# Transformer block: causal multi-head attention followed by a gated GELU feed-forward layer

A Trainium2 kernel in raw Bass, and a series of changes to it. Each change is traced through the code, then its result is given.

The kernel loops over batches `b` and four head sets `s`, and the `pe` stream spreads each set's work over sixteen places. `pe` fills a ring of three V banks (row maxima, projections, transposes), a ring of three A banks (scores, first FFN product), `pv_bank` and `ffn_bank`; `dve` drains the V ring, while `act` drains the A ring with exponentials and GELU. DMAs issued from `sp`, `pool` and `act` build the stacked operands `q_stack` and `k_stack`. Counting semaphores order everything across engines: `v_filled` and `v_freed` for the V ring, `e_filled` and `e_freed` for scores, `g_filled`, `g_freed` and `ffn2_done` for the FFN. Within `pe`, matmuls start and complete in program order, as the Trainium skill states in "TensorE: Matmul & The Clock Gate".

## The inputs

The reference program's inputs, by name, type and shape:

~~~text
L0_attn_x: float32 [4, 512, 128]
L0_attn_w_attn: float32 [128, 384]
L0_attn_b_attn: float32 [384]
L0_attn_w_proj: float32 [128, 128]
L0_attn_b_proj: float32 [128]
L0_ffn_gate_w: float32 [8, 128]
L0_ffn_gate_b: float32 [8]
L0_ffn_rms_w: float32 [8]
L0_ffn_w1: float32 [8, 128, 256]
L0_ffn_b1: float32 [8, 256]
L0_ffn_w2: float32 [8, 256, 128]
L0_ffn_b2: float32 [8, 128]
~~~

## The kernel

This version passes the check below. Parts that the changes do not touch are left out, as marked.

~~~python
from contextlib import ExitStack
from concourse import mybir
ALU = mybir.AluOpType
ACT = mybir.ActivationFunctionType
AX = mybir.AxisListType
F32 = mybir.dt.float32
F32R = mybir.dt.float32r
BF16 = mybir.dt.bfloat16
I32 = mybir.dt.int32
P = 128
QUADS = 4
QR = P // QUADS
TERMS = 3
MASKED = -3.0e38
MASKED_SCORE = -1.0e30
EPS_LN = 1e-5
EPS_F32 = 1.1920929e-07
EPS_GATE = 1e-6
RSQRT_GUESS = 0x5F3759DF
V_BANKS, A_BANKS = 3, 3
KINDS = 3
ROW_D, ROW_Q, CONST_TERM = 16, 4, 3
ALIBI_D, MAX_D = 4, 6
MAX_ROWS = MAX_D * ROW_D + CONST_TERM
C_IDENT, C_MASK, C_KEY, C_QUERY, C_QUAD = 0, 128, 640, 1152, 1156
PLACES = 16
EARLY_PLAN = {
    "max": (-1, 0, 2, 3, 4, 5, 6, 8, 8, 9, 11, 11), "take_max": (12,),
    "exp": (4, 4, 5, 6, 8, 8, 9, 11, 11, 13, 14, 14), "pv": (11, 15), "pv_last": (0,),
}
LATER_PLAN = {
    "max": (-1, -1, 2, 3, 4, 5, 6, 7, 8, 9, 10, 11), "take_max": (13,),
    "exp": (4, 5, 6, 7, 8, 9, 10, 10, 12, 13, 14, 15), "pv": (12, 15), "pv_last": (0,),
}
STAGES = {
    "y_low": (2, 14, 0), "y_high": (0, 4, 1), "y_norm": (0, 5, 1), "attention": (0, 7, 1),
    "z_norm": (0, 13, 1), "z": (0, 15, 1), "logits": (2, 4, 1), "route": (2, 13, 1), "gates": (3, 13, 1),
    "ffn": (1, 14, 2), "x_stats": (0, 15, -1), "x_norm": (1, 7, -1), "x": (1, 10, -1), "k": (1, 12, -1),
    "q": (1, 15, -1), "v": (1, 14, -1), "b2": (2, 15, 0),
}
SCALAR_STAGES = {
    "k_high": (1, 7, -1), "q_high": (1, 11, -1), "gates": (3, 1, 1),
}
TILES = (5, 1, 5, 5)
LAST_TILES = (2, 2, 4)
FFN1_AT = (1, 1, 2, 2, 4)
FFN2_AT = (4, 7, 9, 11, 14)
FFN_TAIL_AT, LOGITS_TAIL_AT = 4, 8
SPLIT_TILES, SPLIT_RING, FFN2_LAG = 14, 4, 3
def due(stages, b, s, k, batches):
    return [(name, b - behind) for name, (step, place, behind) in stages.items()
            if (s, k) == (step, place) and 0 <= b - behind < batches]
def block_kernel(nc, x, w_attn, w_proj, w1, w2, columns, rows, consts, out):
    B, T, C = x.shape
    H = 16
    D = C // H
    NT = w2.shape[1]
    E = (columns.shape[1] - NT - 2) // 2
    TB = T // P
    SETS = H // QUADS
    UNITS = KINDS * QUADS
    HB = 6
    Q_LOADS = 16 * TERMS
    K_LOADS = 16 * 2
    K_LOW_LOADS = 16
    assert C == P and T == 512 and D == 8 and NT == 16
    MAX_BLOCKS = [[3], [2, 0], [1]]
    KEY_BLOCKS = [[0], [1, 3], [2]]
    KIND_AT = [0, 512, 1024]
    PCOLS = 1280
    with ExitStack() as ctx:
        def sb(name, shape, dt=F32):
            return ctx.enter_context(nc.sbuf_tensor(name, shape, dt))
        def bank(name):
            return ctx.enter_context(nc.psum_tensor(name, [P, 512], F32))
        def sem(name):
            return ctx.enter_context(nc.semaphore(name))
# ... lines 78 to 111 left out
        q_hi = sb("q_hi", [P, T], F32R)
        q_lo = sb("q_lo", [P, T], F32R)
        k_hi = sb("k_hi", [P, T], F32R)
        k_lo = sb("k_lo", [P, T], F32R)
        q_stack = [sb(f"q_stack{i}", [P, SETS, T], F32R) for i in range(2)]
        k_stack = sb("k_stack", [P, SETS, QUADS, T], F32R)
        w2_hi = k_stack[:, 0, :, :].rearrange("p q t -> p (q t)")
        w2_lo = k_stack[:, 1, :, :].rearrange("p q t -> p (q t)")
        hidden_hi = k_stack[:, 2, :, :]
        hidden_lo = k_stack[:, 3, :, :]
        v_ones = [sb(f"v_ones{i}", [P, TB, SETS, QUADS, QR]) for i in range(2)]
        row_max = sb("row_max", [P, 2, TB * QUADS])
        unused = sb("unused", [P, V_BANKS, T], BF16)
        m_hi = sb("m_hi", [TB * QUADS, P], F32R)
        m_lo = sb("m_lo", [TB * QUADS, P], F32R)
        probs = sb("probs", [P, 2, QUADS, PCOLS])
        y_raw = sb("y_raw", [P, 2, T])
        rden = sb("rden", [P, 2, TB * QUADS, 2])
        y_norm = sb("y_norm", [P, TB * C])
        yT = sb("yT", [P, T])
# ... lines 132 to 167 left out
        q_loaded = sem("q_loaded")
        k_loaded = [[sem(f"k_loaded{half}{q}") for q in range(QUADS)] for half in range(2)]
        k_low_loaded = [[sem(f"k_low_loaded{half}{q}") for q in range(QUADS)] for half in range(2)]
        m_loaded = sem("m_loaded")
        stored = sem("stored")
        wa_split = sem("wa_split")
        w1_split = sem("w1_split")
        w2_split = sem("w2_split")
        hidden_split = sem("hidden_split")
        v_const = sem("v_const")
        zeros_set = sem("zeros_set")
        mask_ready = sem("mask_ready")
        q_const = sem("q_const")
        k_const = sem("k_const")
        v_filled = sem("v_filled")
        v_freed = sem("v_freed")
        e_filled = sem("e_filled")
# ... lines 185 to 220 left out
        def q_count(b):
            return Q_LOADS * b + 16 * max(0, b - 2)
        def next_set(b, s):
            return (b, s + 1) if s < SETS - 1 else (b + 1, 0)
        def plan(n):
            return EARLY_PLAN if n <= SETS else LATER_PLAN
        def planned(b, s, k, what):
            return [unit for unit, place in enumerate(plan(SETS * b + s)[what]) if place == k]
        def maxima_due(n, k):
            units = []
            for ahead in (1, 2):
                for unit, place in enumerate(plan(n + ahead - 1)["max"]):
                    at = place if (n + ahead) % SETS else max(place, 0)
                    if at == k - PLACES * (ahead - 1) and n + ahead < SETS * B:
                        units.append(((n + ahead) // SETS, (n + ahead) % SETS, unit))
            return units
# ... lines 237 to 243 left out
        def send_k(queue, part, half, g, q, loaded):
            rows = QR * q + half * QR // 2
            queue.dma_start(k_stack[ROW_Q * q + g::ROW_D, 2 * half:2 * half + 2, q, :].bitcast(F32),
                            part[rows:rows + QR // 2, :].bitcast(F32)).then_inc(loaded, 16)
        def inverse_sqrt(engine, settle, y, src, scale, eps, v, t, fused=False):
            settle(engine.tensor_scalar(v, src, scale, eps, ALU.mult, ALU.add))
            settle(engine.tensor_scalar(y.bitcast(I32), v.bitcast(I32), -0.5, float(RSQRT_GUESS), ALU.mult, ALU.add))
# ... lines 251 to 262 left out
        def _(sp):
# ... lines 264 to 271 left out
            def load_q(b):
                if b >= 2:
                    sp.wait_ge(e_filled, UNITS * SETS * (b - 1))
                    sp.dma_start(q_stack[b % 2][MAX_ROWS:MAX_ROWS + 2 * ROW_D - CONST_TERM:ROW_Q, :, :].bitcast(F32),
                                 zeros[0:2 * QUADS * SETS, :]).then_inc(q_loaded, 16)
                if b < 2:
                    sp.wait_ge(q_const, SETS * (b + 1))
                for g, part in ((0, 0), (1, 0), (2, 1)):
                    sp.wait_ge(q_split, 2 * b + part + 1)
                    sp.dma_start(q_stack[b % 2][g::ROW_Q, :, :].bitcast(F32),
                                 (q_hi, q_lo)[part][:].bitcast(F32)).then_inc(q_loaded, 16)
            def load_k(b, half, quads=range(QUADS)):
                if b == 0:
                    sp.wait_ge(k_const, QUADS * (half + 1))
                else:
                    sp.wait_ge(e_filled, UNITS * (SETS * (b - 1) + 2 * half + 2))
                sp.wait_ge(k_split, 2 * b + 1)
                for q in quads:
# ... lines 290 to 296 left out
            def store(b):
                sp.wait_ge(result_ready, b + 1)
                sp.dma_start(out_view[b], result[:]).then_inc(stored, 16)
# ... lines 300 to 310 left out
            sp.dma_start(w_proj_sb[:], w_proj).then_inc(wp_loaded, 16)
            sp.dma_start(w2_sb[:], w2).then_inc(w2_loaded, 16)
            load_residual(0)
            load_x(1)
# ... lines 315 to 333 left out
        def _(pool):
            def split(src, hi, lo, done, step):
                pool.tensor_copy(hi, src).then_inc(done, 1)
                pool.wait_ge(done, step + 1)
                pool.tensor_tensor(lo, src, hi.bitcast(F32), ALU.subtract).then_inc(done, 1)
            def split_low(b, part):
                full, hi, lo, parts, loads, count = (
# ... lines 341 to 343 left out
                if b >= 1:
                    for loaded in loads:
                        pool.wait_ge(loaded, count)
                pool.tensor_tensor(lo[:], full[:], hi[:].bitcast(F32), ALU.subtract).then_inc(parts, 1)
            def set_ones(tile, e):
                slots = tile[:].rearrange("p n (s e) q i -> p (n s) e q i", e=2)[:, :, e, :, :]
                pool.memset(slots[:, :, :, 16 + 8 * e:24 + 8 * e], 1.0).then_inc(v_const, 1)
            def load_k_low(b, half):
                if b == 0:
                    pool.wait_ge(k_const, QUADS * (half + 1))
                else:
                    pool.wait_ge(e_filled, UNITS * (SETS * (b - 1) + 2 * half + 2))
                pool.wait_ge(k_split, 2 * b + 2)
                for q in range(QUADS):
                    send_k(pool, k_lo, half, 1, q, k_low_loaded[half][q])
            steps = [0]
            def settle(ins):
                steps[0] += 1
                ins.then_inc(pool_step, 1)
                pool.wait_ge(pool_step, steps[0])
# ... lines 364 to 371 left out
            def norm_logits(b):
                pool.wait_ge(square_ready, b + 1)
                inverse_sqrt(pool, settle, inverse_rms[:], mean_square[:], 1.0 / E, EPS_F32, var[:, 0, :], var[:, 1, :])
                settle(pool.tensor_tensor(lg2[:], lg[:], inverse_rms[:].unsqueeze(2).to_broadcast([P, TB, E]), ALU.mult))
                pool.tensor_tensor(lg[:], lg2[:], rms_rows.unsqueeze(1).to_broadcast([P, TB, E]),
                                   ALU.mult).then_inc(logits_normed, 1)
# ... lines 378 to 397 left out
            def residual(b):
                pool.wait_ge(xres_loaded, 16 * (b + 1))
                if b >= 1:
                    pool.wait_ge(x2_ready, b)
                pool.tensor_tensor(xb_res[:], x_res[:], b_proj_rows.unsqueeze(1).to_broadcast([P, TB, C]),
                                   ALU.add).then_inc(xb_ready, 1)
            for b in range(B):
                for s in range(SETS):
# ... lines 406 to 416 left out
                    if b == 0 and s == 0:
                        pool.wait_ge(w1_loaded, 16)
                        split(w1_sb[:], w1_hi[:], w1_lo[:], w1_split, 0)
                        pool.wait_ge(rows_loaded, 32)
                        split(gate_sb, gate_parts[:, 0:E], gate_parts[:, E:2 * E], w1_split, 2)
                    if s == 2:
                        residual(b)
            pool.wait_ge(e_filled, UNITS * SETS * B)
            pool.wait_ge(w2_loaded, 16)
            split(w2_sb[:].rearrange("p n c -> p (n c)"), w2_hi, w2_lo, w2_split, 0)
            norm_logits(B - 1)
        @block.scalar
        def _(act):
            uses = [0]
            def a_bank():
                uses[0] += 1
                return a_ring[(uses[0] - 1) % A_BANKS]
            def exp_unit(b, s, kind, q):
                n = SETS * b + s
                unit = UNITS * n + QUADS * kind + q
                act.wait_ge(e_filled, unit + 1)
                if n >= 2 and kind == 0 and q == 0:
                    act.wait_ge(pv_done, n - 1)
                cols = 128 * sum(TB - j for j in KEY_BLOCKS[kind])
                act.activation(probs[:, n % 2, q, KIND_AT[kind]:KIND_AT[kind] + cols],
                               a_bank()[:, 0:cols], ACT.Exp).then_inc(e_freed, 1)
            def evacuate_pv(b, half):
                act.wait_ge(pv_done, SETS * b + 2 * half + 2)
                if b >= 1:
                    act.wait_ge(y_norm_ready, 2 * (b - 1) + half + 1)
                act.activation(y_raw[:, half, :], pv_bank[:], ACT.Copy).then_inc(pv_evacuated, 1)
            def gelu_tile(b, m):
                n = NT * b + m
                act.wait_ge(g_filled, n + 1)
                if b == 0 and m == 0:
                    act.wait_ge(rows_loaded, 32)
                    act.wait_ge(w1_split, 2)
                if n >= HB:
                    act.wait_ge(ffn2_done, n - HB + 1)
                act.activation(hidden[:, n % HB, :], a_bank()[:], ACT.Gelu,
                               bias=b1_cols[:, m:m + 1]).then_inc(g_freed, 1)
            def evacuate_ffn(b):
                act.wait_ge(ffn2_done, NT * (b + 1))
                if b == 0:
                    act.wait_ge(b2_ready, 1)
                else:
                    act.wait_ge(result_ready, b)
                act.activation(ffn_T[:], ffn_bank[:], ACT.Identity, bias=b2_sum[:, 0:1]).then_inc(ffn_evacuated, 1)
            def gate_exponentials(b):
                act.wait_ge(gate_in, b + 1)
                act.activation(lge[:], lg2[:], ACT.Exp, scale=2.0).then_inc(gate_exp, 1)
            def split_high(b, part):
                full, hi, ready, parts, loads, count = (
                    (k_full, k_hi, k_ready, k_split, k_loaded[0] + k_loaded[1], K_LOADS * b),
                    (q_full, q_hi, q_ready, q_split, [q_loaded], q_count(b)))[part]
                act.wait_ge(ready, b + 1)
                if b >= 1:
                    for loaded in loads:
                        act.wait_ge(loaded, count)
                act.activation(hi[:], full[:], ACT.Copy).then_inc(parts, 1)
            def q_constants(i):
                for s in range(SETS):
                    act.activation(q_stack[i][:, s, :], zeros[:], ACT.Identity,
                                   bias=cst[:, C_QUERY + s:C_QUERY + s + 1]).then_inc(q_const, 1)
            def k_constants(half):
                for q in range(QUADS):
                    act.activation(k_stack[:, 2 * half:2 * half + 2, q, :],
                                   cst[:, C_KEY:C_KEY + T].unsqueeze(1).to_broadcast([P, 2, T]),
                                   ACT.Copy, scale=cst[:, C_QUAD + q:C_QUAD + q + 1]).then_inc(k_const, 1)
            act.wait_ge(zeros_set, 1)
            act.activation(lge[:], zeros[:, 0:TB * E].rearrange("p (n e) -> p n e", n=TB), ACT.Exp)
            act.wait_ge(cst_loaded, 16)
            k_constants(0)
            q_constants(0)
            split_high(0, 0)
            split_high(0, 1)
            act.wait_ge(k_const, QUADS)
            act.wait_ge(k_split, 1)
            for q in (1, 2):
                for g in (0, 2):
# ... lines 497 to 499 left out
            for b in range(B):
                for s in range(SETS):
# ... lines 502 to 507 left out
                        gelu_tile(fb, m)
                    if s == 0 and b >= 1 and not tiles:
                        evacuate_pv(b - 1, 1)
                    if s == 2:
                        evacuate_pv(b, 0)
                    for unit in range(UNITS):
                        exp_unit(b, s, unit // QUADS, unit % QUADS)
                        for stage, of in due(SCALAR_STAGES, b, s, unit, B):
                            if stage == "gates":
                                gate_exponentials(of)
                            if stage == "k_high" and of >= 1:
                                split_high(of, 0)
                            if stage == "q_high" and of >= 1:
                                split_high(of, 1)
            evacuate_pv(B - 1, 1)
# ... lines 523 to 532 left out
        def _(pe):
            uses = [0]
            a_uses = []
            def v_bank():
                n = uses[0]
                uses[0] += 1
                if n >= V_BANKS:
                    pe.wait_ge(v_freed, n - V_BANKS + 1)
                return v_ring[n % V_BANKS]
            def a_bank(freed, count):
                n = len(a_uses)
                a_uses.append((freed, count))
                if n >= A_BANKS:
                    pe.wait_ge(*a_uses[n - A_BANKS])
                return a_ring[n % A_BANKS]
            def split_product(dst, lhs, rhs):
                pe.matmul(dst, lhs[0], rhs[0], start=True, stop=False)
                pe.matmul(dst, lhs[0], rhs[1], start=False, stop=False)
                return pe.matmul(dst, lhs[1], rhs[0], start=False, stop=True)
            def idle_products(count):
                for _ in range(count):
                    pe.matmul(ffn_bank[:], unused[:, 0, 0:P], unused[:, 0, :], start=True, stop=True)
            def transpose_x(b):
                pe.wait_ge(xn_ready, b + 1)
                if b == 0:
                    pe.wait_ge(ident_set, 1)
                dst = v_bank()
                for n in range(TB):
                    last = pe.transpose(dst[:, n * P:(n + 1) * P], xn[:, n, :], ident)
                last.then_inc(v_filled, 1)
            def project_qk(b, part):
                pe.wait_ge(xT_ready, b + 1)
                if b == 0:
                    pe.wait_ge(wa_split, 2)
                cols = slice(part * C, (part + 1) * C)
                dst = v_bank()
                split_product(dst[:], (w_attn_hi[:, cols], w_attn_lo[:, cols]),
                              (xT_hi[:], xT_lo[:])).then_inc(v_filled, 1)
            def project_v(b):
                cols = slice(2 * C, 3 * C)
                dst = v_bank()
                for n in range(TB):
                    tok = slice(n * P, (n + 1) * P)
                    last = split_product(dst[:, tok], (xT_hi[:, tok], xT_lo[:, tok]),
                                         (w_attn_hi[:, cols], w_attn_lo[:, cols]))
                last.then_inc(v_filled, 1)
            def max_unit(b, s, k):
                if k == 0 and b < 2 and s == 0:
                    pe.wait_ge(q_const, SETS * (b + 1))
                if k == 0 and b == 0 and s % 2 == 0:
                    pe.wait_ge(k_const, QUADS * (s // 2 + 1))
                if k == 0:
                    pe.wait_ge(q_loaded, q_count(b + 1))
                q, kind = k // KINDS, k % KINDS
                if kind == 0 and s % 2 == 0:
                    pe.wait_ge(k_loaded[s // 2][q], K_LOADS * (b + 1))
                    pe.wait_ge(k_low_loaded[s // 2][q], K_LOW_LOADS * (b + 1))
                dst = v_bank()
                at = 0
                for n in MAX_BLOCKS[kind]:
                    last = pe.matmul(dst[:, at:at + P * (n + 1)], q_stack[b % 2][:, s, n * P:(n + 1) * P],
                                     k_stack[:, s, q, 0:P * (n + 1)], start=True, stop=True)
                    at += P * (n + 1)
                last.then_inc(v_filled, 1)
            def transpose_max(b, s):
                n = SETS * b + s
                pe.wait_ge(max_ready, n + 1)
                dst = v_bank()
                pe.transpose(dst[0:TB * QUADS, 0:P], row_max[:, n % 2, :], ident).then_inc(v_filled, 1)
            def exp_unit(b, s, k):
                n = SETS * b + s
                kind, q = k // QUADS, k % QUADS
                if n == 0 and k == 0:
                    pe.wait_ge(mask_ready, 2)
                if k == 0:
                    pe.wait_ge(m_loaded, 32 * (n + 1))
                dst = a_bank(e_freed, UNITS * n + k + 1)
                at = 0
                for j in KEY_BLOCKS[kind]:
                    pe.matmul(dst[:, at:at + P * (TB - j)], k_stack[:, s, q, j * P:(j + 1) * P],
                              q_stack[b % 2][:, s, j * P:T], start=(at == 0), stop=False, skip_group_check=True)
                    at += P * (TB - j)
                blocks = len(KEY_BLOCKS[kind])
                diagonal = dst[:].rearrange("p (a t) -> p a t", t=P)[:, 0::3, :][:, 0:blocks, :]
                pe.matmul(diagonal, ident_bf[:], score_mask[:].unsqueeze(1).to_broadcast([P, blocks, P]),
                          start=False, stop=True, skip_group_check=True).then_inc(e_filled, 1)
            def pv(b, s, kind):
                n = SETS * b + s
                pe.wait_ge(e_freed, UNITS * n + QUADS * (kind + 1))
                if kind == 0 and s == 0:
                    pe.wait_ge(v_ready, b + 1)
                    if b == 0:
                        pe.wait_ge(v_const, 2)
                    if b == 1:
                        pe.wait_ge(v_const, 4)
                if kind == 0 and s % 2 == 0 and n >= 2:
                    pe.wait_ge(pv_evacuated, n // 2)
                at = KIND_AT[kind]
                for j in KEY_BLOCKS[kind]:
                    cols = P * (TB - j)
                    for q in range(QUADS):
                        last = pe.matmul(pv_bank[QR * q:QR * (q + 1), j * P:T], v_ones[b % 2][:, j, s, q, :],
                                         probs[:, n % 2, q, at:at + cols],
                                         start=(s % 2 == 0 and j == 0), stop=(s % 2 == 1 and j == 2),
                                         tile_position=(0, QR * q), skip_group_check=True)
                    at += cols
                if kind == KINDS - 1:
                    last.then_inc(pv_done, 1)
            def transpose_y(b, half):
                pe.wait_ge(pv_evacuated, 2 * b + half + 1)
                dst = v_bank()
                for n in range(TB):
                    last = pe.transpose(dst[:, n * P:(n + 1) * P], y_raw[:, half, n * P:(n + 1) * P], ident)
                last.then_inc(v_filled, 1)
            def transpose_y_norm(b):
                pe.wait_ge(y_norm_ready, 2 * (b + 1))
                dst = v_bank()
                for n in range(TB):
                    last = pe.transpose(dst[:, n * P:(n + 1) * P], y_norm[:, n * P:(n + 1) * P], ident)
                last.then_inc(v_filled, 1)
            def project_y(b):
                pe.wait_ge(yT_ready, b + 1)
# ... lines 655 to 657 left out
                for n in range(TB):
                    last = pe.matmul(dst[:, n * P:(n + 1) * P], yT[:, n * P:(n + 1) * P], w_proj_sb[:],
                                     start=True, stop=True)
                last.then_inc(v_filled, 1)
            def transpose_z(b):
                pe.wait_ge(z_ready, b + 1)
                dst = v_bank()
                for n in range(TB):
                    last = pe.transpose(dst[:, n * P:(n + 1) * P], z[:, n, :], ident)
                last.then_inc(v_filled, 1)
            def logits(b):
                pe.wait_ge(zT_ready, b + 1)
                if b == 0:
                    pe.wait_ge(w1_split, 4)
                dst = v_bank()
                for n in range(TB):
                    tok = slice(n * P, (n + 1) * P)
                    sums = dst[:, 2 * n * E:2 * (n + 1) * E]
                    pe.matmul(sums, zT_hi[:, tok], gate_parts[:], start=True, stop=False)
                    last = pe.matmul(sums, zT_lo[:, tok], gate_parts[:], start=False, stop=True)
                last.then_inc(v_filled, 1)
            def ffn1(b, m):
                n = NT * b + m
                if m == 0:
                    pe.wait_ge(zT_ready, b + 1)
                dst = a_bank(g_freed, n + 1)
                cols = slice(m * P, (m + 1) * P)
                split_product(dst[:], (w1_hi[:, cols], w1_lo[:, cols]), (zT_hi[:], zT_lo[:])).then_inc(g_filled, 1)
            def ffn2(b, m):
                n = NT * b + m
                pe.wait_ge(g_freed, n + 1)
                if b == 0 and m == 0:
                    pe.wait_ge(w2_loaded, 16)
                if b >= 1 and m == 0:
                    pe.wait_ge(ffn_evacuated, b)
                pe.matmul(ffn_bank[:], w2_sb[:, m, :], hidden[:, n % HB, :], start=(m == 0),
                          stop=(m == NT - 1)).then_inc(ffn2_done, 1)
            def ffn2_tail(m):
                b = B - 1
                if m >= SPLIT_TILES:
                    ffn2(b, m)
                    return
                if m == 0:
                    pe.wait_ge(w2_split, 2)
                    pe.wait_ge(ffn_evacuated, b)
                pe.wait_ge(hidden_split, m + 1)
                cols, i = slice(m * C, (m + 1) * C), m % SPLIT_RING
                pe.matmul(ffn_bank[:], w2_hi[:, cols], hidden_hi[:, i, :], start=(m == 0), stop=False)
                pe.matmul(ffn_bank[:], w2_hi[:, cols], hidden_lo[:, i, :], start=False, stop=False)
                pe.matmul(ffn_bank[:], w2_lo[:, cols], hidden_hi[:, i, :], start=False,
                          stop=False).then_inc(ffn2_done, 1)
            def transpose_ffn(b):
                pe.wait_ge(ffn_evacuated, b + 1)
                dst = v_bank()
                for n in range(TB):
                    last = pe.transpose(dst[:, n * P:(n + 1) * P], ffn_T[:, n * P:(n + 1) * P], ident)
                last.then_inc(v_filled, 1)
            def side(b, s, k):
                for stage, of in due(STAGES, b, s, k, B):
                    if stage == "y_low":
                        transpose_y(of, 0)
                    if stage == "y_high":
                        transpose_y(of, 1)
                    if stage == "y_norm":
                        transpose_y_norm(of)
                    if stage == "attention":
                        project_y(of)
                    if stage == "z":
                        transpose_z(of)
                    if stage == "logits":
                        logits(of)
                    if stage == "ffn":
                        transpose_ffn(of)
                    if stage == "x":
                        transpose_x(of)
                    if stage == "q":
                        project_qk(of, 0)
                    if stage == "k":
                        project_qk(of, 1)
                    if stage == "v":
                        project_v(of)
                fb, tiles = chunk(b, s)
                for m, at in zip(tiles, FFN1_AT):
                    if k == at:
                        ffn1(fb, m)
                for m, at in zip(tiles, FFN2_AT):
                    if k == at:
                        ffn2(fb, m)
            pe.wait_ge(warm_set, 1)
            idle_products(18)
            transpose_x(0)
            idle_products(3)
            project_qk(0, 1)
            project_qk(0, 0)
            project_v(0)
            idle_products(12)
            for k in range(UNITS):
                max_unit(0, 0, k)
            transpose_max(0, 0)
            for k in range(PLACES):
                for unit in maxima_due(-1, k):
                    if unit[1] == 1:
                        max_unit(*unit)
            for b in range(B):
                for s in range(SETS):
                    n = SETS * b + s
                    for k in range(PLACES):
                        side(b, s, k)
                        for unit in maxima_due(SETS * b + s, k):
                            max_unit(*unit)
                        if planned(b, s, k, "take_max") and next_set(b, s)[0] < B:
                            transpose_max(*next_set(b, s))
# ... lines 770 to 777 left out
            for i, m in enumerate(tiles):
# ... lines 779 to 784 left out
                    transpose_y_norm(B - 1)
                if i == 3:
                    project_y(B - 1)
            ffn2(B - 2, NT - 2)
            transpose_z(B - 1)
            ffn2(B - 2, NT - 1)
            for m in range(NT + FFN2_LAG):
                if m < NT:
                    ffn1(B - 1, m)
                if m == FFN_TAIL_AT:
                    transpose_ffn(B - 2)
                if m >= FFN2_LAG:
                    ffn2_tail(m - FFN2_LAG)
                if m == LOGITS_TAIL_AT:
                    logits(B - 1)
            transpose_ffn(B - 1)
        @block.vector
        def _(dve):
            uses = [0]
            steps = [0]
            def v_bank():
                uses[0] += 1
                dve.wait_ge(v_filled, uses[0])
                return v_ring[(uses[0] - 1) % V_BANKS]
            def settle(ins):
                steps[0] += 1
                ins.then_inc(dve_step, 1)
                dve.wait_ge(dve_step, steps[0])
            def split(src, hi, lo, freed, ready):
                settle(dve.tensor_copy(hi, src))
                settle(dve.tensor_tensor(lo, src, hi.bitcast(F32), ALU.subtract))
                dve.sem_inc(freed, 1)
                dve.sem_inc(ready, 1)
# ... lines 818 to 829 left out
            def take_x(b):
                dve.wait_ge(x_loaded, 16 * (b + 1))
                if b >= 1:
                    dve.wait_ge(xn_ready, b)
                statistics(x_in, stats1, mv1, x_stats_ready)
            def root_x():
                dve.wait_ge(x_stats_ready, 1)
                inverse_sqrt(dve, settle, rstd1[:], mv1[:, :, 1], 1.0, EPS_LN, rt[:, 0, :], rt[:, 1, :], fused=True)
                dve.sem_inc(x_rstd_ready, 1)
            def root_z(b):
                dve.wait_ge(z_stats_ready, b + 1)
                inverse_sqrt(dve, settle, rstd2[:], mv2[:, :, 1], 1.0, EPS_LN, rt[:, 0, :], rt[:, 1, :], fused=True)
                dve.sem_inc(z_rstd_ready, 1)
            def normalise_x(b):
                dve.wait_ge(x_stats_ready, b + 1)
                dve.wait_ge(x_rstd_ready, b + 1)
                if b >= 1:
                    dve.wait_ge(xT_ready, b)
                normalise(x_in, mv1, rstd1, xn, xn_ready)
            def normalise_z(b):
                dve.wait_ge(z_stats_ready, b + 1)
                dve.wait_ge(z_rstd_ready, b + 1)
                normalise(x2[b % 2], mv2, rstd2, z, z_ready)
# ... lines 853 to 864 left out
            def split_q_low():
                dve.wait_ge(q_split, 1)
                dve.tensor_tensor(q_lo[:], q_full[:], q_hi[:].bitcast(F32), ALU.subtract).then_inc(q_split, 1)
            def take_k(b):
                bank_ = v_bank()
                if b == 0:
                    dve.wait_ge(rows_loaded, 32)
                else:
                    dve.wait_ge(k_split, 2 * b)
                settle(dve.tensor_scalar(k_full[:], bank_[:], bk, None, ALU.add))
                dve.sem_inc(v_freed, 1)
                dve.sem_inc(k_ready, 1)
            def take_v(b):
                bank_ = v_bank()
                if b < 2:
                    dve.wait_ge(v_const, 2 * (b + 1))
                else:
                    dve.wait_ge(pv_done, SETS * (b - 1))
                for s in range(SETS):
                    at = 8 * (s % 2)
                    src = bank_[:].rearrange("p (n q s i) -> p n q s i", n=TB, q=QUADS, s=SETS)[:, :, :, s, :]
                    bias = bv_rows.rearrange("p (a q s i) -> p a q s i", a=1, q=QUADS, s=SETS)[:, :, :, s, :]
                    ins = dve.tensor_tensor(v_ones[b % 2][:, :, s, :, at:at + D], src,
                                            bias.to_broadcast([P, TB, QUADS, D]), ALU.add)
                settle(ins)
                dve.sem_inc(v_freed, 1)
                dve.sem_inc(v_ready, 1)
            def max_unit(b, s, k):
                n = SETS * b + s
                q, kind = k // KINDS, k % KINDS
                bank_ = v_bank()
                at = 0
                for t in MAX_BLOCKS[kind]:
                    cols = P * (t + 1)
                    ins = dve.tensor_tensor_reduce(unused[:, (uses[0] - 1) % V_BANKS, at:at + cols],
                                                   bank_[:, at:at + cols],
                                                   cst[:, C_MASK + T - cols:C_MASK + T], 1.0, MASKED,
                                                   ALU.add, ALU.max,
                                                   row_max[:, n % 2, q * TB + t:q * TB + t + 1])
                    at += cols
                ins.then_inc(v_freed, 1)
                if k == UNITS - 1:
                    dve.wait_ge(v_freed, uses[0])
                    dve.sem_inc(max_ready, 1)
            def take_max(b, s):
                n = SETS * b + s
                bank_ = v_bank()
                if n >= 1:
                    dve.wait_ge(m_loaded, 32 * n)
                src = bank_[0:TB * QUADS, 0:P]
                settle(dve.tensor_scalar(m_hi[:], src, -1.0, None, ALU.mult))
                settle(dve.scalar_tensor_tensor(out=m_lo[:], in0=src, scalar=-1.0, in1=m_hi[:].bitcast(F32),
                                                op0=ALU.mult, op1=ALU.subtract))
                dve.sem_inc(v_freed, 1)
                dve.sem_inc(m_ready, 1)
# ... lines 920 to 940 left out
            def take_zT(b):
                bank_ = v_bank()
                if b >= 1:
                    dve.wait_ge(g_filled, NT * b)
                split(bank_[:], zT_hi[:], zT_lo[:], v_freed, zT_ready)
            def take_logits(b):
                bank_ = v_bank()
                sums = bank_[:, 0:2 * TB * E].rearrange("p (n a e) -> p n a e", n=TB, a=2)
                settle(dve.tensor_tensor(lg2[:], sums[:, :, 0, :], gate_b_rows.unsqueeze(1).to_broadcast([P, TB, E]),
                                         ALU.add))
                settle(dve.tensor_tensor(lg[:], lg2[:], sums[:, :, 1, :], ALU.add))
                dve.sem_inc(v_freed, 1)
                settle(dve.tensor_tensor(lg2[:], lg[:], lg[:], ALU.mult))
                dve.tensor_reduce(mean_square[:], lg2[:], AX.X, ALU.add).then_inc(square_ready, 1)
            def route(b):
                dve.wait_ge(logits_normed, b + 1)
                settle(dve.tensor_reduce(rt[:, 3, :], lg[:], AX.X, ALU.max))
                dve.tensor_tensor(lg2[:], lg[:], rt[:, 3, :].unsqueeze(2).to_broadcast([P, TB, E]),
                                  ALU.subtract).then_inc(gate_in, 1)
            def take_gates(b):
                dve.wait_ge(gate_exp, b + 1)
                settle(dve.tensor_reduce(rt[:, 0, :], lge[:], AX.X, ALU.add))
                settle(dve.reciprocal(rt[:, 1, :], rt[:, 0, :]))
                settle(dve.tensor_scalar(rt[:, 2, :], rt[:, 1, :], EPS_GATE, None, ALU.add))
                settle(dve.reciprocal(rt[:, 3, :], rt[:, 2, :]))
                settle(dve.tensor_tensor(gate[b % 2][:], rt[:, 1, :], rt[:, 3, :], ALU.mult))
            def take_ffn(b):
                bank_ = v_bank()
                if b >= 1:
                    dve.wait_ge(stored, 16 * b)
                for n in range(TB):
                    ins = dve.scalar_tensor_tensor(out=result[:, n, :], in0=bank_[:, n * P:(n + 1) * P],
                                                   scalar=gate[b % 2][:, n:n + 1], in1=x2[b % 2][:, n, :],
                                                   op0=ALU.mult, op1=ALU.add)
                settle(ins)
                dve.sem_inc(v_freed, 1)
                dve.sem_inc(result_ready, 1)
            def split_hidden(m):
                n, i = NT * (B - 1) + m, m % SPLIT_RING
                if m == 0:
                    dve.wait_ge(e_filled, UNITS * SETS * B)
                dve.wait_ge(g_freed, n + 1)
                if m >= SPLIT_RING:
                    dve.wait_ge(ffn2_done, n - SPLIT_RING + 1)
                settle(dve.tensor_copy(hidden_hi[:, i, :], hidden[:, n % HB, :]))
                dve.tensor_tensor(hidden_lo[:, i, :], hidden[:, n % HB, :], hidden_hi[:, i, :].bitcast(F32),
                                  ALU.subtract).then_inc(hidden_split, 1)
            def side(b, s, k):
                for stage, of in due(STAGES, b, s, k, B):
                    if stage == "y_low":
                        take_y(of, 0)
                    if stage == "y_high":
                        take_y(of, 1)
                    if stage == "y_norm":
                        take_yT(of)
                    if stage == "attention":
                        take_attention(of)
                    if stage == "z_norm":
                        normalise_z(of)
                    if stage == "z":
                        take_zT(of)
                    if stage == "logits":
                        take_logits(of)
                    if stage == "route":
                        route(of)
                    if stage == "gates":
                        take_gates(of)
                    if stage == "ffn":
                        take_ffn(of)
                    if stage == "b2" and of == 0:
                        dve.tensor_reduce(b2_sum[:], b2_cols, AX.X, ALU.add).then_inc(b2_ready, 1)
                    if stage == "x_stats":
                        take_x(of)
                    if stage == "x_norm":
                        normalise_x(of)
                    if stage == "x":
                        take_xT(of)
                    if stage == "q":
                        take_q(of)
                    if stage == "k":
                        take_k(of)
                    if stage == "v":
                        take_v(of)
            dve.memset(unused[:, 0, :], 1.0).then_inc(warm_set, 1)
            take_x(0)
            root_x()
            normalise_x(0)
            take_xT(0)
            take_k(0)
            take_q(0)
            split_q_low()
            take_v(0)
            dve.wait_ge(mask_loaded, 16)
            for k in range(UNITS):
                max_unit(0, 0, k)
            take_max(0, 0)
            for k in range(PLACES):
                for unit in maxima_due(-1, k):
                    if unit[1] == 1:
                        max_unit(*unit)
            for b in range(B):
                for s in range(SETS):
# ... lines 1043 to 1048 left out
            take_y(B - 1, 1)
            take_yT(B - 1)
            take_attention(B - 1)
            root_z(B - 1)
            normalise_z(B - 1)
            take_zT(B - 1)
            for m in range(SPLIT_TILES):
                split_hidden(m)
                if m == FFN_TAIL_AT - 1:
                    take_ffn(B - 2)
                if m == LOGITS_TAIL_AT - 1:
                    take_logits(B - 1)
            route(B - 1)
            take_gates(B - 1)
            take_ffn(B - 1)
def constants(H, T):
    import numpy as np
    SETS = H // QUADS
# ... lines 1067 to 1087 left out
def kernel(**inputs):
# ... lines 1089 to 1093 left out
    E, C, F = w1.shape
# ... lines 1095 to 1109 left out
    args = [nc.dram_tensor(name, v.shape, mybir.dt.from_np(v.dtype), kind="ExternalInput").ap()
            for name, v in arrays.items()]
    args.append(nc.dram_tensor("out", x.shape, F32, kind="ExternalOutput").ap())
# ... lines 1113 to 1116 left out
~~~

## The check

Each version is built for the chip and then run in the instruction-level simulator with its race detector on. The run must end, and the outputs must be finite and agree with the reference within bounds. A version can fail by a data race (a PSUM bank conflict among them), a semaphore race, a deadlock, NaN or inf, wrong values, a read of memory that it has not written, or a refusal by the build. The simulator fills memory that was never written with NaN and refuses most reads of bytes that still belong to an earlier tile.

## Change 1, to the kernel above

~~~diff
--- before.py
+++ after.py
@@ -26,11 +26,11 @@
 PLACES = 16
 EARLY_PLAN = {
     "max": (-1, 0, 2, 3, 4, 5, 6, 8, 8, 9, 11, 11), "take_max": (12,),
-    "exp": (4, 4, 5, 6, 8, 8, 9, 11, 11, 13, 14, 14), "pv": (11, 15), "pv_last": (0,),
+    "exp": (4, 4, 5, 6, 8, 8, 9, 11, 12, 14), "pv": (11, 15), "pv_last": (0,),
 }
 LATER_PLAN = {
     "max": (-1, -1, 2, 3, 4, 5, 6, 7, 8, 9, 10, 11), "take_max": (13,),
-    "exp": (4, 5, 6, 7, 8, 9, 10, 10, 12, 13, 14, 15), "pv": (12, 15), "pv_last": (0,),
+    "exp": (4, 5, 6, 7, 8, 9, 10, 10, 13, 15), "pv": (12, 15), "pv_last": (0,),
 }
 STAGES = {
     "y_low": (2, 14, 0), "y_high": (0, 4, 1), "y_norm": (0, 5, 1), "attention": (0, 7, 1),
@@ -39,7 +39,7 @@
     "q": (1, 15, -1), "v": (1, 14, -1), "b2": (2, 15, 0),
 }
 SCALAR_STAGES = {
-    "k_high": (1, 7, -1), "q_high": (1, 11, -1), "gates": (3, 1, 1),
+    "k_high": (1, 7, -1), "q_high": (1, 9, -1), "gates": (3, 1, 1),
 }
 TILES = (5, 1, 5, 5)
 LAST_TILES = (2, 2, 4)
@@ -58,7 +58,10 @@
     E = (columns.shape[1] - NT - 2) // 2
     TB = T // P
     SETS = H // QUADS
-    UNITS = KINDS * QUADS
+    KIND_UNITS = [[(0,), (1,), (2,), (3,)], [(0,), (1,), (2,), (3,)], [(0, 1), (2, 3)]]
+    EXP_UNITS = [(kind, quads) for kind in range(KINDS) for quads in KIND_UNITS[kind]]
+    KIND_END = [4, 8, 10]
+    UNITS = len(EXP_UNITS)
     HB = 6
     Q_LOADS = 16 * TERMS
     K_LOADS = 16 * 2
@@ -431,15 +434,16 @@
             def a_bank():
                 uses[0] += 1
                 return a_ring[(uses[0] - 1) % A_BANKS]
-            def exp_unit(b, s, kind, q):
+            def exp_unit(b, s, unit):
                 n = SETS * b + s
-                unit = UNITS * n + QUADS * kind + q
-                act.wait_ge(e_filled, unit + 1)
-                if n >= 2 and kind == 0 and q == 0:
+                kind, quads = EXP_UNITS[unit]
+                act.wait_ge(e_filled, UNITS * n + unit + 1)
+                if n >= 2 and unit == 0:
                     act.wait_ge(pv_done, n - 1)
                 cols = 128 * sum(TB - j for j in KEY_BLOCKS[kind])
-                act.activation(probs[:, n % 2, q, KIND_AT[kind]:KIND_AT[kind] + cols],
-                               a_bank()[:, 0:cols], ACT.Exp).then_inc(e_freed, 1)
+                act.activation(probs[:, n % 2, quads[0]:quads[-1] + 1, KIND_AT[kind]:KIND_AT[kind] + cols],
+                               a_bank()[:, 0:len(quads) * cols].rearrange("p (q t) -> p q t", t=cols),
+                               ACT.Exp).then_inc(e_freed, 1)
             def evacuate_pv(b, half):
                 act.wait_ge(pv_done, SETS * b + 2 * half + 2)
                 if b >= 1:
@@ -511,7 +515,7 @@
                     if s == 2:
                         evacuate_pv(b, 0)
                     for unit in range(UNITS):
-                        exp_unit(b, s, unit // QUADS, unit % QUADS)
+                        exp_unit(b, s, unit)
                         for stage, of in due(SCALAR_STAGES, b, s, unit, B):
                             if stage == "gates":
                                 gate_exponentials(of)
@@ -601,24 +605,28 @@
                 pe.transpose(dst[0:TB * QUADS, 0:P], row_max[:, n % 2, :], ident).then_inc(v_filled, 1)
             def exp_unit(b, s, k):
                 n = SETS * b + s
-                kind, q = k // QUADS, k % QUADS
+                kind, quads = EXP_UNITS[k]
                 if n == 0 and k == 0:
                     pe.wait_ge(mask_ready, 2)
                 if k == 0:
                     pe.wait_ge(m_loaded, 32 * (n + 1))
                 dst = a_bank(e_freed, UNITS * n + k + 1)
                 at = 0
-                for j in KEY_BLOCKS[kind]:
-                    pe.matmul(dst[:, at:at + P * (TB - j)], k_stack[:, s, q, j * P:(j + 1) * P],
-                              q_stack[b % 2][:, s, j * P:T], start=(at == 0), stop=False, skip_group_check=True)
-                    at += P * (TB - j)
-                blocks = len(KEY_BLOCKS[kind])
-                diagonal = dst[:].rearrange("p (a t) -> p a t", t=P)[:, 0::3, :][:, 0:blocks, :]
+                diagonals = []
+                for q in quads:
+                    for j in KEY_BLOCKS[kind]:
+                        pe.matmul(dst[:, at:at + P * (TB - j)], k_stack[:, s, q, j * P:(j + 1) * P],
+                                  q_stack[b % 2][:, s, j * P:T], start=(at == 0), stop=False, skip_group_check=True)
+                        diagonals.append(at // P)
+                        at += P * (TB - j)
+                blocks = len(diagonals)
+                step = diagonals[-1] or 1
+                diagonal = dst[:].rearrange("p (a t) -> p a t", t=P)[:, 0::step, :][:, 0:blocks, :]
                 pe.matmul(diagonal, ident_bf[:], score_mask[:].unsqueeze(1).to_broadcast([P, blocks, P]),
                           start=False, stop=True, skip_group_check=True).then_inc(e_filled, 1)
             def pv(b, s, kind):
                 n = SETS * b + s
-                pe.wait_ge(e_freed, UNITS * n + QUADS * (kind + 1))
+                pe.wait_ge(e_freed, UNITS * n + KIND_END[kind])
                 if kind == 0 and s == 0:
                     pe.wait_ge(v_ready, b + 1)
                     if b == 0:
~~~

The change merges the kind-2 score products into two-quad units, so that `UNITS` becomes ten, and updates the exp plans, `exp_unit` on both engines and the wait in `pv`. Two things are to be checked: whether the start flag and `diagonal` cover both quads that share one bank, and whether the `max_unit` loops and the `max_ready` increment, which read `UNITS`, cover every `row_max` column that `transpose_max` reads.

`KEY_BLOCKS[2]` is `[2]`, so the two quads of a kind-2 unit fill columns 0:256 and 256:512 of one bank. Only the first product has `at == 0`; its start flag clears the written bits of the whole bank (the Trainium skill, "PSUM — Partial Sum Buffer"), so the second product overwrites. `diagonals` is `[0, 2]`, `step` is 2, and the slice takes blocks 0 and 2. Both quads are covered.

`max_unit` still decodes `k // KINDS, k % KINDS`: twelve units for sixteen columns `q * TB + t`. With `UNITS` at ten, `for k in range(UNITS)` stops on both engines at k = 9, which is quad 3, kind 0, column 15. Columns 12, 13 and 14 belong to k = 10 and 11 and stay unwritten, yet `dve` raises `max_ready` at k = 9.

`transpose_max(0, 0)` then transposes all sixteen columns into V use 14, `v_ring[2]`. Rows 12 to 14 there become NaN. The plans list twelve maxima for later sets, where `max_ready` would precede units 10 and 11; set 0 is transposed earlier.

Verdict: it produces NaN or inf.

Result: the version produced NaN or inf.

~~~text
NonfiniteError: v_ring2 has 384 nan elements, 18.75%
~~~

## Change 2, to the kernel above

~~~diff
--- before.py
+++ after.py
@@ -25,11 +25,11 @@
 C_IDENT, C_MASK, C_KEY, C_QUERY, C_QUAD = 0, 128, 640, 1152, 1156
 PLACES = 16
 EARLY_PLAN = {
-    "max": (-1, 0, 2, 3, 4, 5, 6, 8, 8, 9, 11, 11), "take_max": (12,),
+    "max": (-1, 0, 2, 3, 4, 5, 6, 8, 9, 9, 11), "take_max": (12,),
     "exp": (4, 4, 5, 6, 8, 8, 9, 11, 11, 13, 14, 14), "pv": (11, 15), "pv_last": (0,),
 }
 LATER_PLAN = {
-    "max": (-1, -1, 2, 3, 4, 5, 6, 7, 8, 9, 10, 11), "take_max": (13,),
+    "max": (-1, -1, 2, 3, 4, 5, 6, 7, 9, 10, 11), "take_max": (13,),
     "exp": (4, 5, 6, 7, 8, 9, 10, 10, 12, 13, 14, 15), "pv": (12, 15), "pv_last": (0,),
 }
 STAGES = {
@@ -64,7 +64,8 @@
     K_LOADS = 16 * 2
     K_LOW_LOADS = 16
     assert C == P and T == 512 and D == 8 and NT == 16
-    MAX_BLOCKS = [[3], [2, 0], [1]]
+    MAX_UNITS = [(3, (0,)), (2, (0,)), (3, (1,)), (2, (1,)), (1, (0, 1)), (3, (2,)), (2, (2,)),
+                 (3, (3,)), (2, (3,)), (1, (2, 3)), (0, (0, 1, 2, 3))]
     KEY_BLOCKS = [[0], [1, 3], [2]]
     KIND_AT = [0, 512, 1024]
     PCOLS = 1280
@@ -583,17 +584,14 @@
                     pe.wait_ge(k_const, QUADS * (s // 2 + 1))
                 if k == 0:
                     pe.wait_ge(q_loaded, q_count(b + 1))
-                q, kind = k // KINDS, k % KINDS
-                if kind == 0 and s % 2 == 0:
-                    pe.wait_ge(k_loaded[s // 2][q], K_LOADS * (b + 1))
-                    pe.wait_ge(k_low_loaded[s // 2][q], K_LOW_LOADS * (b + 1))
-                dst = v_bank()
-                at = 0
-                for n in MAX_BLOCKS[kind]:
-                    last = pe.matmul(dst[:, at:at + P * (n + 1)], q_stack[b % 2][:, s, n * P:(n + 1) * P],
-                                     k_stack[:, s, q, 0:P * (n + 1)], start=True, stop=True)
-                    at += P * (n + 1)
-                last.then_inc(v_filled, 1)
+                n, quads = MAX_UNITS[k]
+                if n == TB - 1 and s % 2 == 0:
+                    pe.wait_ge(k_loaded[s // 2][quads[0]], K_LOADS * (b + 1))
+                    pe.wait_ge(k_low_loaded[s // 2][quads[0]], K_LOW_LOADS * (b + 1))
+                cols = P * (n + 1)
+                dst = v_bank()[:, 0:len(quads) * cols].rearrange("p (q t) -> p q t", t=cols)
+                pe.matmul(dst, q_stack[b % 2][:, s, n * P:(n + 1) * P],
+                          k_stack[:, s, quads[0]:quads[-1] + 1, 0:cols], start=True, stop=True).then_inc(v_filled, 1)
             def transpose_max(b, s):
                 n = SETS * b + s
                 pe.wait_ge(max_ready, n + 1)
@@ -751,7 +749,7 @@
             project_qk(0, 0)
             project_v(0)
             idle_products(12)
-            for k in range(UNITS):
+            for k in range(len(MAX_UNITS)):
                 max_unit(0, 0, k)
             transpose_max(0, 0)
             for k in range(PLACES):
@@ -891,19 +889,18 @@
                 dve.sem_inc(v_ready, 1)
             def max_unit(b, s, k):
                 n = SETS * b + s
-                q, kind = k // KINDS, k % KINDS
+                t, quads = MAX_UNITS[k]
                 bank_ = v_bank()
-                at = 0
-                for t in MAX_BLOCKS[kind]:
-                    cols = P * (t + 1)
+                cols = P * (t + 1)
+                for i, q in enumerate(quads):
+                    at = i * cols
                     ins = dve.tensor_tensor_reduce(unused[:, (uses[0] - 1) % V_BANKS, at:at + cols],
                                                    bank_[:, at:at + cols],
                                                    cst[:, C_MASK + T - cols:C_MASK + T], 1.0, MASKED,
                                                    ALU.add, ALU.max,
                                                    row_max[:, n % 2, q * TB + t:q * TB + t + 1])
-                    at += cols
                 ins.then_inc(v_freed, 1)
-                if k == UNITS - 1:
+                if k == len(MAX_UNITS) - 1:
                     dve.wait_ge(v_freed, uses[0])
                     dve.sem_inc(max_ready, 1)
             def take_max(b, s):
@@ -1031,7 +1028,7 @@
             split_q_low()
             take_v(0)
             dve.wait_ge(mask_loaded, 16)
-            for k in range(UNITS):
+            for k in range(len(MAX_UNITS)):
                 max_unit(0, 0, k)
             take_max(0, 0)
             for k in range(PLACES):
~~~

The change regroups the row-maximum products by query block into the eleven entries of `MAX_UNITS`, some spanning several quads, and adjusts the plans. Two things are to be checked: whether the `k_loaded` and `k_low_loaded` waits at `n == TB - 1` precede every read of `k_stack` for the quads of a unit, and whether the bank slices filled by `pe` match those that `dve` reduces into `row_max`.

In `MAX_UNITS` the block-3 units of quads 0, 1, 2 and 3 stand at indices 0, 2, 5 and 7, and in an even set each waits for its quad's `k_loaded` and `k_low_loaded`. Block 2 of the same quad follows directly, `(1, (0, 1))` stands at 4, `(1, (2, 3))` at 9 and the four-quad unit at 10. Both plans list eleven nondecreasing places, so `pe` issues a set in index order. One load fills `2 * half:2 * half + 2`, so an even set's waits serve the odd set too. Place -1 becomes place 15 two sets ahead (for set 0 of a batch, place 0 one set ahead), behind the next set's last unit at place 11. Every read stands behind its waits.

On `pe`, the rearranged `dst` puts quad i at column `i * cols`; `dve` reduces from `at = i * cols`. The widths are 512, 384, 2 × 256 and 4 × 128, within one bank. Each of the four blocks meets each of the four quads once, so all sixteen `row_max` columns are written. `max_ready` rises at k = 10, after the wait for `v_freed`.

Verdict: it passes the check.

Result: the version passed the check.

## Change 3, to the kernel above

This one passes the check and is taken as given; later changes start from it.

~~~diff
--- before.py
+++ after.py
@@ -46,7 +46,6 @@
 FFN1_AT = (1, 1, 2, 2, 4)
 FFN2_AT = (4, 7, 9, 11, 14)
 FFN_TAIL_AT, LOGITS_TAIL_AT = 4, 8
-SPLIT_TILES, SPLIT_RING, FFN2_LAG = 14, 4, 3
 def due(stages, b, s, k, batches):
     return [(name, b - behind) for name, (step, place, behind) in stages.items()
             if (s, k) == (step, place) and 0 <= b - behind < batches]
@@ -115,13 +114,10 @@
         k_lo = sb("k_lo", [P, T], F32R)
         q_stack = [sb(f"q_stack{i}", [P, SETS, T], F32R) for i in range(2)]
         k_stack = sb("k_stack", [P, SETS, QUADS, T], F32R)
-        w2_hi = k_stack[:, 0, :, :].rearrange("p q t -> p (q t)")
-        w2_lo = k_stack[:, 1, :, :].rearrange("p q t -> p (q t)")
-        hidden_hi = k_stack[:, 2, :, :]
-        hidden_lo = k_stack[:, 3, :, :]
         v_ones = [sb(f"v_ones{i}", [P, TB, SETS, QUADS, QR]) for i in range(2)]
         row_max = sb("row_max", [P, 2, TB * QUADS])
         unused = sb("unused", [P, V_BANKS, T], BF16)
+        warm = sb("warm", [P, T], BF16)
         m_hi = sb("m_hi", [TB * QUADS, P], F32R)
         m_lo = sb("m_lo", [TB * QUADS, P], F32R)
         probs = sb("probs", [P, 2, QUADS, PCOLS])
@@ -172,8 +168,6 @@
         stored = sem("stored")
         wa_split = sem("wa_split")
         w1_split = sem("w1_split")
-        w2_split = sem("w2_split")
-        hidden_split = sem("hidden_split")
         v_const = sem("v_const")
         zeros_set = sem("zeros_set")
         mask_ready = sem("mask_ready")
@@ -421,9 +415,6 @@
                         split(gate_sb, gate_parts[:, 0:E], gate_parts[:, E:2 * E], w1_split, 2)
                     if s == 2:
                         residual(b)
-            pool.wait_ge(e_filled, UNITS * SETS * B)
-            pool.wait_ge(w2_loaded, 16)
-            split(w2_sb[:].rearrange("p n c -> p (n c)"), w2_hi, w2_lo, w2_split, 0)
             norm_logits(B - 1)
         @block.scalar
         def _(act):
@@ -551,7 +542,7 @@
                 return pe.matmul(dst, lhs[1], rhs[0], start=False, stop=True)
             def idle_products(count):
                 for _ in range(count):
-                    pe.matmul(ffn_bank[:], unused[:, 0, 0:P], unused[:, 0, :], start=True, stop=True)
+                    pe.matmul(ffn_bank[:], warm[:, 0:P], warm[:], start=True, stop=True)
             def transpose_x(b):
                 pe.wait_ge(xn_ready, b + 1)
                 if b == 0:
@@ -692,20 +683,6 @@
                     pe.wait_ge(ffn_evacuated, b)
                 pe.matmul(ffn_bank[:], w2_sb[:, m, :], hidden[:, n % HB, :], start=(m == 0),
                           stop=(m == NT - 1)).then_inc(ffn2_done, 1)
-            def ffn2_tail(m):
-                b = B - 1
-                if m >= SPLIT_TILES:
-                    ffn2(b, m)
-                    return
-                if m == 0:
-                    pe.wait_ge(w2_split, 2)
-                    pe.wait_ge(ffn_evacuated, b)
-                pe.wait_ge(hidden_split, m + 1)
-                cols, i = slice(m * C, (m + 1) * C), m % SPLIT_RING
-                pe.matmul(ffn_bank[:], w2_hi[:, cols], hidden_hi[:, i, :], start=(m == 0), stop=False)
-                pe.matmul(ffn_bank[:], w2_hi[:, cols], hidden_lo[:, i, :], start=False, stop=False)
-                pe.matmul(ffn_bank[:], w2_lo[:, cols], hidden_hi[:, i, :], start=False,
-                          stop=False).then_inc(ffn2_done, 1)
             def transpose_ffn(b):
                 pe.wait_ge(ffn_evacuated, b + 1)
                 dst = v_bank()
@@ -758,6 +735,7 @@
                 for unit in maxima_due(-1, k):
                     if unit[1] == 1:
                         max_unit(*unit)
+                        idle_products(4)
             for b in range(B):
                 for s in range(SETS):
                     n = SETS * b + s
@@ -788,13 +766,13 @@
             ffn2(B - 2, NT - 2)
             transpose_z(B - 1)
             ffn2(B - 2, NT - 1)
-            for m in range(NT + FFN2_LAG):
+            for m in range(NT + 2):
                 if m < NT:
                     ffn1(B - 1, m)
                 if m == FFN_TAIL_AT:
                     transpose_ffn(B - 2)
-                if m >= FFN2_LAG:
-                    ffn2_tail(m - FFN2_LAG)
+                if m >= 2:
+                    ffn2(B - 1, m - 2)
                 if m == LOGITS_TAIL_AT:
                     logits(B - 1)
             transpose_ffn(B - 1)
@@ -975,16 +953,6 @@
                 settle(ins)
                 dve.sem_inc(v_freed, 1)
                 dve.sem_inc(result_ready, 1)
-            def split_hidden(m):
-                n, i = NT * (B - 1) + m, m % SPLIT_RING
-                if m == 0:
-                    dve.wait_ge(e_filled, UNITS * SETS * B)
-                dve.wait_ge(g_freed, n + 1)
-                if m >= SPLIT_RING:
-                    dve.wait_ge(ffn2_done, n - SPLIT_RING + 1)
-                settle(dve.tensor_copy(hidden_hi[:, i, :], hidden[:, n % HB, :]))
-                dve.tensor_tensor(hidden_lo[:, i, :], hidden[:, n % HB, :], hidden_hi[:, i, :].bitcast(F32),
-                                  ALU.subtract).then_inc(hidden_split, 1)
             def side(b, s, k):
                 for stage, of in due(STAGES, b, s, k, B):
                     if stage == "y_low":
@@ -1021,7 +989,7 @@
                         take_k(of)
                     if stage == "v":
                         take_v(of)
-            dve.memset(unused[:, 0, :], 1.0).then_inc(warm_set, 1)
+            dve.memset(warm[:], 1.0).then_inc(warm_set, 1)
             take_x(0)
             root_x()
             normalise_x(0)
@@ -1052,12 +1020,8 @@
             root_z(B - 1)
             normalise_z(B - 1)
             take_zT(B - 1)
-            for m in range(SPLIT_TILES):
-                split_hidden(m)
-                if m == FFN_TAIL_AT - 1:
-                    take_ffn(B - 2)
-                if m == LOGITS_TAIL_AT - 1:
-                    take_logits(B - 1)
+            take_ffn(B - 2)
+            take_logits(B - 1)
             route(B - 1)
             take_gates(B - 1)
             take_ffn(B - 1)
~~~

## Change 4, on top of change 3

~~~diff
--- before.py
+++ after.py
@@ -117,7 +117,6 @@
         v_ones = [sb(f"v_ones{i}", [P, TB, SETS, QUADS, QR]) for i in range(2)]
         row_max = sb("row_max", [P, 2, TB * QUADS])
         unused = sb("unused", [P, V_BANKS, T], BF16)
-        warm = sb("warm", [P, T], BF16)
         m_hi = sb("m_hi", [TB * QUADS, P], F32R)
         m_lo = sb("m_lo", [TB * QUADS, P], F32R)
         probs = sb("probs", [P, 2, QUADS, PCOLS])
@@ -542,7 +541,7 @@
                 return pe.matmul(dst, lhs[1], rhs[0], start=False, stop=True)
             def idle_products(count):
                 for _ in range(count):
-                    pe.matmul(ffn_bank[:], warm[:, 0:P], warm[:], start=True, stop=True)
+                    pe.matmul(ffn_bank[:], unused[:, 0, 0:P], unused[:, 0, :], start=True, stop=True)
             def transpose_x(b):
                 pe.wait_ge(xn_ready, b + 1)
                 if b == 0:
@@ -989,7 +988,7 @@
                         take_k(of)
                     if stage == "v":
                         take_v(of)
-            dve.memset(warm[:], 1.0).then_inc(warm_set, 1)
+            dve.memset(unused[:, 0, :], 1.0).then_inc(warm_set, 1)
             take_x(0)
             root_x()
             normalise_x(0)
~~~

The change removes the `warm` buffer and points both the initial memset and `idle_products` at `unused[:, 0, :]`. Two things are to be checked: whether the memset that increments `warm_set` covers everything the first idle products read, and whether the idle products issued between the `max_unit` calls are ordered against the `max_unit` writes of `dve` to slot 0 of `unused`.

`dve.memset(unused[:, 0, :], 1.0)` fills all 512 columns of slot 0 and raises `warm_set` on completion. `pe.wait_ge(warm_set, 1)` stands before the first idle product, whose operands are columns 0:128 and 0:512 of that slot. Every operand byte is written.

`pe` gives V uses 0 to 3 to x, k, q and v, 4 to 15 to the twelve maxima, 16 to `transpose_max(0, 0)` and 17 to `max_unit(0, 1, 0)`. `dve` writes slot `(uses[0] - 1) % V_BANKS`, so the maxima reach slot 0 at uses 6, 9, 12 and 15. The first 33 idle products precede the product of use 6 in `pe` order, and `dve` waits for that product through `v_filled`.

The last four idle products follow `transpose_max(0, 0)`, which waits for `max_ready`; `dve` raises it once `v_freed` shows sixteen uses, so all four slot-0 writes are done. Use 17, possibly open meanwhile, writes slot 2. Use 18 needs a `v_filled` increment issued behind the four. Their sums land in `ffn_bank`, which `ffn2(0, 0)` overwrites with `start=True`.

Verdict: it passes the check.

Result: the version passed the check.
